# A change to a kernel

A Trainium2 kernel in raw Bass. Each change is traced through the code before it is run; then its result is given, and at the end why.

## The inputs

From the reference program:

~~~python
kernel_name = 'mk_vit_tower_cls_d1_tok_img1024_r4_2eb281'
~~~

The reference program's inputs, by name, type and shape:

~~~text
x: float32 [16, 3, 256, 256]
cls_tok: float32 [1, 1, 256]
L0_attn_in_proj_w: float32 [768, 256]
L0_attn_in_proj_b: float32 [768]
L0_attn_out_w: float32 [256, 256]
L0_attn_out_b: float32 [256]
L0_ffn_w1: float32 [1024, 256]
L0_ffn_conv_w: float32 [1024, 1, 3]
L0_ffn_conv_b: float32 [1024]
L0_ffn_w2: float32 [256, 1024]
~~~

## The kernel

This version passes the check below. Parts that the changes do not touch are left out, as marked.

~~~python
from contextlib import ExitStack
import concourse.bass as bass
from concourse import mybir
ALU = mybir.AluOpType
ACT = mybir.ActivationFunctionType
AX = mybir.AxisListType.X
F32 = mybir.dt.float32
F16 = mybir.dt.float16
BF16 = mybir.dt.bfloat16
I32 = mybir.dt.int32
I16 = mybir.dt.int16
P = 128
B, CH, H, W = 16, 3, 256, 256
D = 256
S = H + 1
TOPK = 27
SCALE_SLOTS = ((), (), (0, 1), (2, 3), (4, 5, 6), (7,), (8,), (), (9, 10), (11, 12, 13), (14, 15), ())
TAKE_SLOTS = ((), (), (), (0, 1), (2, 3), (4, 5, 6), (7,), (), (8,), (9, 10), (11, 12, 13), (14, 15))
SILU_SLOTS = (6, 9)
TILE_SLOTS = tuple((2 * k, 2 * k + 1) for k in range(8)) + ((),)
TAIL_SILU = (5, 8)
GB = 4
GROUPS = B // GB
BLK = P // GB
ROWS = H // BLK
ROW9 = ROWS + 1
PAIRS = ROWS // 2
PADW = W + 2
SLOTS = 32
HEADS, HD = 16, 16
HEADS_HALF = HEADS // 2
FF = 1024
FT = FF // P
DT = D // P
HI_MASK = -4096
MASK_8 = -65536
MASK_16 = -256
GRID = 2.0 ** 11
STEP = 2.0 ** 12
ROUND = 1.5 * 2.0 ** 23
TINY = 1e-36
EPS = 1e-5
C_IDENT, C_IOTA, C_MEAN, C_MEANC, C_ONES = 0, 128, 256, 384, 512
C_MASKH = 640
C_COL = C_MASKH + HEADS_HALF
K_TINY, K_ROWBASE, K_KEEP, K_FIRST, K_EPS, K_NROUND = range(6)
C_WIDTH = C_COL + 6
# ... lines 48 to 66 left out
class Chain:
    def __init__(self, eng, sem, base=0, lag=0):
        self.eng, self.sem, self.base, self.lag, self.n = eng, sem, base, lag, 0
    def __call__(self, ins):
        self.n += 1
        ins.then_inc(self.sem, 1)
        if self.n > self.lag:
            self.eng.wait_ge(self.sem, self.base + self.n - self.lag)
    def all(self):
        self.eng.wait_ge(self.sem, self.base + self.n)
    def row(self, f):
        if f == 1:
            self.all()
def tower_kernel(nc, x, cls_tok, w_in, b_qk, b_v, w_out, b_out, w1, conv_w, conv_b, w2, const, out):
    U_STEPS = 60
    NORM_STEPS = 50
    G_STEPS = 40
    TILE_STEPS = 30
    QUANT_STEPS = FT
    IMG_IN = 16 * 2 * GB * CH
    FIRST_IN = 16 * GB * CH
    OUT_DONE = 16 * (GB + 1)
    with ExitStack() as ctx:
        def sb(name, shape, dt=F32):
            return ctx.enter_context(nc.sbuf_tensor(name, shape, dt))
        def sem(name):
            return ctx.enter_context(nc.semaphore(name))
        psum = ctx.enter_context(nc.psum_tensor("psum", [P, 8 * 512], F32))
# ... lines 95 to 100 left out
        def col(k, n=P):
            return cst[0:n, C_COL + k:C_COL + k + 1]
        img = sb("img", [P, CH, ROWS + 2, PADW])
# ... lines 104 to 116 left out
        wscale = sb("wscale", [P, 2])
        e9 = sb("e9", [P, ROW9])
        small = sb("small", [P, 16, ROW9])
        small2 = sb("small2", [P, 3, ROW9])
        token = sb("token", [P, 8, ROW9])
        onehot = sb("onehot", [P, ROW9, P])
        onehotT = sb("onehotT", [P, ROW9, P])[:, :, :]
        slot9 = sb("slot9", [P, ROW9])
        xT = sb("xT", [P, DT, GB, S])
        topk = sb("topk", [GB, 6, S])
        best = sb("best", [GB, 4, 8])
        cnt = sb("cnt", [GB, 2])
        clsslot = sb("clsslot", [GB, BLK])
        red = sb("red", [P, ROW9, 30])
        def arena(name, words):
            mem, used = sb(name, [P, words]), [0]
            def take(n):
                used[0] += n
                assert used[0] <= words, (name, used)
                return mem[:, used[0] - n:used[0]]
            def again():
                used[0] = 0
            return take, again
        take, again = arena("arena1", 18 * CH * W)
        tmp = [[take(CH * W).rearrange("p (c w) -> p c w", c=CH) for _ in range(7)] for _ in range(2)]
        edge = take(4 * CH * W).rearrange("p (r c w) -> p r c w", r=4, c=CH)
        sh16 = sb("sh16", [P, 2, CH, W], F16)
        again()
        ln = [take(ROW9 * D).rearrange("p (r w) -> p r w", w=D) for _ in range(4)]
        fmax = take(ROW9 * P).rearrange("p (j b r) -> p j b r", j=ROW9, b=GB)
        s2B = fmax
        again()
        ydw_odd = take(FT * S).rearrange("p (t n) -> p t n", t=FT)
        take, again = arena("arena2", FT * ROW9 * P)
# ... lines 151 to 160 left out
        V = take(2 * 2 * D).rearrange("p (f t n) -> p f t n", f=2, t=2)
# ... lines 162 to 171 left out
        def fq_tile(t):
            room = f4[:, t - 1, :, :, :].rearrange("p j b r -> p (j b r)") if t else xT.rearrange("p t b n -> p (t b n)")
            return room[:, 0:ROW9 * P // 2].bitcast(BF16)
# ... lines 175 to 190 left out
        nident, n2ident = onehot[:, 0, :], onehot[:, 1, :]
        def stencil_parts(region):
            base, cut = region * 1024, 2
            return [(psum[:, base + a * W:base + b * W], a, b) for a, b in ((0, cut), (cut, CH))]
        def stencil_sum(region):
            return psum[:, region * 1024:region * 1024 + CH * W].rearrange("p (c w) -> p c w", c=CH)
        EDGE_ORDER = (0, 2, 1, 3, 4, 5, 6, 7, 8, 9)
        def short(a):
            return a.bitcast(I16)[:, :, 0:W]
        ones_row = topk[:, 5, :]
        def y_row(j):
            return y8[:, j, :] if j < ROWS else ycls[:, 0, :]
        e_dram = nc.dram_tensor("e_dram", [P, ROWS], F32).ap()
        s_dram = nc.dram_tensor("s_dram", [P, ROWS], F32).ap()
        c_dram = nc.dram_tensor("c_dram", [P, 1], F32).ap()
        ec_dram = nc.dram_tensor("ec_dram", [1, 1], F32).ap()
        table_in = sem("table_in")
        const_in = sem("const_in")
        w1_in, w2_in = sem("w1_in"), sem("w2_in")
# ... lines 210 to 215 left out
        vstep_u = sem("vstep_u"); vstep = sem("vstep"); vstep0 = sem("vstep0")
        maxsq = sem("maxsq"); squares2 = sem("squares2")
        gpad_zero = sem("gpad_zero")
        vnorm = sem("vnorm"); vtiles = sem("vtiles"); vquant = sem("vquant")
        h_saved = sem("h_saved")
        diagonals = sem("diagonals")
        conv_psum = sem("conv_psum"); conv_taken = sem("conv_taken")
        weights_in = sem("weights_in")
        vcls_psum = sem("vcls_psum"); sum2 = sem("sum2"); mean2 = sem("mean2")
        gy_ready = sem("gy_ready"); gx_ready = sem("gx_ready"); mags = sem("mags")
        edge_moved = sem("edge_moved")
        maxima = sem("maxima"); recips = sem("recips")
        quot = sem("quot")
        ratio = sem("ratio"); hisq = sem("hisq")
        arg = sem("arg"); halfrecip = sem("halfrecip")
        root16 = sem("root16"); root16sq = sem("root16sq")
        rstep = sem("rstep"); rstepsq = sem("rstepsq")
        root_in = sem("root_in"); root_seed = sem("root_seed")
        wabs = sem("wabs"); wsum = sem("wsum")
        root2 = sem("root2")
# ... lines 236 to 265 left out
        def load_rows(queue, g, b, lo, hi_, landed):
            block_rows, first = (slice(0, BLK), lo) if lo < ROWS else (slice(1, BLK + 1), lo - ROWS)
            src = x[bass.ds((g * GB + b) * CH, CH), block_rows, first:first + hi_ - lo, :].rearrange("c p r w -> p c r w")
            for c in range(CH):
                queue.dma_start(img[b * BLK:(b + 1) * BLK, c, lo:hi_, :], src[:, c]).then_inc(landed, 16)
        def load_images(queue, g):
            for b in range(GB):
                load_rows(queue, g, b, 0, ROWS, img_in)
                load_rows(queue, g, b, ROWS, ROWS + 2, img_in)
        block = ctx.enter_context(nc.Block())
        @block.sync
        def _(sp):
            def load_weights():
                sp.dma_start(win[:, :, :], w_in.rearrange("(t p) n -> p t n", p=P)).then_inc(weights_in, 16)
                sp.dma_start(wout[:, :, :], w_out.rearrange("(t p) n -> p t n", p=P)).then_inc(weights_in, 16)
# ... lines 281 to 292 left out
            sp.dma_start(bin_col[:, :], b_qk).then_inc(const_in, 16)
            sp.dma_start(bv_row[:, :], b_v[0:1, :].to_broadcast([P, D])).then_inc(const_in, 16)
            sp.dma_start(bo_row[:, :], b_out[0:1, :].to_broadcast([P, D])).then_inc(const_in, 16)
            sp.dma_start(cw[:, :, :], conv_w).then_inc(const_in, 16)
            sp.dma_start(cb[:, :], conv_b).then_inc(const_in, 16)
            def group(g, first=False, last=False):
                if first:
                    sp.wait_ge(stencil_psum, 4 * PAIRS)
                elif not last:
                    sp.wait_ge(gx_ready, g * (2 * PAIRS))
                if not last:
                    load_images(sp, g + 1)
                if not first:
                    sp.wait_ge(f_ready, g * GB)
                    load_weights()
                if first:
                    sp.wait_ge(e_ready, 1)
                    sp.dma_start(ec_dram, e9[0:1, ROWS:ROW9]).then_inc(e_out, 16)
                    sp.wait_ge(e_out, 16)
                    sp.dma_start(topk[:, 0, 0:1], ec_dram.to_broadcast([GB, 1])).then_inc(erow_in, 16)
                sp.wait_ge(e_ready, g + 1)
                sp.dma_start(e_dram, e9[:, 0:ROWS]).then_inc(e_out, 16)
                sp.wait_ge(e_out, g * 16 + 32)
                sp.dma_start(topk[:, 0, 1:S], e_dram.rearrange("(b r) j -> b (r j)", b=GB)).then_inc(erow_in, 16)
                if not first:
                    store(g - 1)
                sp.wait_ge(slots_ready, g + 1)
                sp.dma_start(s_dram.rearrange("(b r) j -> b (r j)", b=GB), topk[:, 4, 1:S]).then_inc(slots_out, 16)
                if not first:
                    sp.wait_ge(out_done, g * OUT_DONE)
# ... lines 323 to 326 left out
            def store(g):
                sp.wait_ge(out_ready, g + 1)
                for b in range(GB):
                    sp.dma_start(out[bass.ds(g * GB + b, 1), 1:S, :].rearrange("o (p r) d -> (o p) r d", r=ROWS),
                                 out9[b * BLK:(b + 1) * BLK, 0:ROWS, :]).then_inc(out_done, 16)
                sp.dma_start(out[bass.ds(g * GB, GB), 0, :], out9[0:P:BLK, ROWS, :]).then_inc(out_done, 16)
            group(0, first=True)
            with sp.Fori(1, GROUPS - 1) as g:
                group(g)
            group(GROUPS - 1, last=True)
            store(GROUPS - 1)
            sp.wait_ge(out_done, GROUPS * OUT_DONE)
        @block.gpsimd
        def _(pool):
            nc.gpsimd.memset(gpad[:, :, :], 0.0).then_inc(gpad_zero, 1)
            nc.gpsimd.memset(ones_row, 1.0).then_inc(ones_set, 1)
        @block.vector
        def _(dve):
            v = nc.vector
            settled = [0]
            def settle():
                settled[0] += 1
                v.memset(idle[:, settled[0]:settled[0] + 1], 0.0)
            def bc(a, n):
                return a.unsqueeze(2).to_broadcast([a.shape[0], a.shape[1], n])
            def hi(out_, in_, mask=HI_MASK):
                return v.tensor_scalar(out_.bitcast(I32), in_.bitcast(I32), mask, None, ALU.bitwise_and)
            def tt(o, a, b, op):
                return v.tensor_tensor(o, a, b, op)
            def stt(o, a, s, b, op0, op1):
                return v.scalar_tensor_tensor(out=o, in0=a, scalar=s, in1=b, op0=op0, op1=op1)
            def ordered_sum(step, rows, src, width, o, ready=None):
# ... lines 359 to 394 left out
            def rows_of(rows):
                return [a[:, 0:rows, :] for a in ln]
            def norm_mean(step, rows):
                mean = small[:, 0, 0:rows]
                ordered_sum(step, rows, h9[:, 0:rows, :], 16, mean)
                step(v.tensor_scalar(mean, mean, -1.0 / D, None, ALU.mult))
            def norm_variance(step, rows, n_root):
                d, q = rows_of(rows)[0:2]
                mean, var = small[:, 0, 0:rows], small[:, 1, 0:rows]
                for j in range(rows):
                    v.tensor_scalar(d[:, j, :], h9[:, j, :], mean[:, j:j + 1], None, ALU.add).then_inc(d_ready, 1)
                dve.wait_ge(squares, n_root)
                ordered_sum(step, rows, q, 8, var)
                v.tensor_scalar(var, var, 1.0 / D, EPS, ALU.mult, ALU.add).then_inc(root_in, 1)
            def norm_rows(step, rows, n_root, before_y=None):
# ... lines 410 to 412 left out
                def rows_stt(o, a, s, b, op1):
                    for j in range(rows):
                        ins = stt(o[:, j, :], a[:, j, :], s[:, j:j + 1], b[:, j, :], ALU.mult, op1)
                    step(ins)
# ... lines 417 to 432 left out
                for j in range(rows):
                    stt(y_row(j), d[:, j, :], nrsd[:, j:j + 1], q16[:, j, :], ALU.mult, ALU.add).then_inc(y_ready, 1)
                dve.wait_ge(squares, n_root + 1)
                ordered_sum(step, rows, q, 8, ssq, root_in)
                exact_root(step, ssq, e9[:, 0:rows], n_root + 1, e_ready)
            def px(row, w):
                return img[:, :, bass.ds(row, 1), w:w + W].rearrange("p c o w -> p c (o w)")
            def edge_row(o, row):
                return stt(o, px(row, 1), 2.0, px(row, 0), ALU.mult, ALU.add)
            def hypotenuse(u, n2, i, slot, gx, gy):
                F = range(2)
                slot(0)
                for f in F:
                    mx = tmp[f][2]
                    dve.wait_ge(mags, n2 + f + 1)
                    tt(mx, gx[f], gy[f], ALU.max).then_inc(maxima, 1)
                for f in F:
                    mn = tmp[f][3]
                    u(tt(mn, gx[f], gy[f], ALU.min))
                for f in F:
                    mx, mn, mh = tmp[f][2:5]
                    dve.wait_ge(maxima, n2 + f + 1)
                    u(hi(mh, mx))
                for f in F:
# ... lines 457 to 459 left out
                for f in F:
                    a, b, mx, mn, mh, ml, t = tmp[f]
                    dve.wait_ge(recips, n2 + f + 1)
                    u(tt(b, mx, t, ALU.mult))
                for f in F:
                    nt, b, mx, mn, mh, ml, t = tmp[f]
                    u(stt(nt, b, -2.0, t, ALU.add, ALU.mult))
                for f in F:
                    nt, q, mx, mn = tmp[f][0:4]
                    u.row(f)
                    stt(short(q), mn, -GRID, nt, ALU.mult, ALU.mult).then_inc(quot, 1)
                slot(2)
                for f in F:
                    nt, q, mx, mn, mh, ml, t = tmp[f]
                    dve.wait_ge(quot, n2 + f + 1)
                    u(stt(t, short(q), 1.0 / GRID, mh, ALU.mult, ALU.mult))
                for f in F:
# ... lines 477 to 487 left out
                for f in F:
                    nt, q, mx, r, mh, ml, t = tmp[f]
                    u.row(f)
                    stt(r, t, -GRID, short(q), ALU.mult, ALU.add).then_inc(ratio, 1)
                slot(3)
                for f in F:
                    nl, q, mx, r, hsq, qr, t = tmp[f]
                    dve.wait_ge(ratio, n2 + f + 1)
                    u(tt(nl, short(q), r, ALU.subtract))
                for f in F:
# ... lines 498 to 503 left out
                for f in F:
                    nl, b, mx, r, hsq, qr, t = tmp[f]
                    dve.wait_ge(hisq, n2 + f + 1)
                    u.row(f)
                    stt(b, hsq, GRID * GRID, t, ALU.add, ALU.subtract).then_inc(arg, 1)
                slot(5)
                for f in F:
                    rsq, b, mx, y0 = tmp[f][0:4]
                    dve.wait_ge(halfrecip, n2 + f + 1)
                    stt(sh16[:, f], b, 2.0, y0, ALU.mult, ALU.mult).then_inc(root16, 1)
                slot(6)
                for f in F:
                    rsq, b = tmp[f][0:2]
                    dve.wait_ge(root16sq, n2 + f + 1)
                    u(tt(rsq, b, rsq, ALU.subtract))
                for f in F:
                    rsq, b, mx, y0, x1 = tmp[f][0:5]
                    u.row(f)
                    stt(short(x1), rsq, STEP, y0, ALU.mult, ALU.mult).then_inc(rstep, 1)
                for f in F:
                    rsq, b, mx, y0, x1, xsq, t = tmp[f]
                    dve.wait_ge(rstep, n2 + f + 1)
                    u(stt(t, short(x1), 2.0 / STEP, sh16[:, f], ALU.mult, ALU.mult))
                for f in F:
                    rsq, t = tmp[f][0], tmp[f][6]
                    u(tt(rsq, rsq, t, ALU.subtract))
                for f in F:
                    x1, xsq, s1 = tmp[f][4:7]
                    u(stt(s1, short(x1), 1.0 / STEP, sh16[:, f], ALU.mult, ALU.add))
                slot(7)
                for f in F:
                    rsq, xsq = tmp[f][0], tmp[f][5]
                    dve.wait_ge(rstepsq, n2 + f + 1)
                    u(tt(rsq, rsq, xsq, ALU.subtract))
                for f in F:
# ... lines 539 to 546 left out
                slot(8)
                for f in F:
                    rsq, t = tmp[f][0], tmp[f][6]
                    u(tt(t[:, 0, :], rsq[:, 0, :], rsq[:, 1, :], ALU.add))
                for f in F:
                    rsq, t = tmp[f][0], tmp[f][6]
                    u(tt(h9[:, bass.ds(2 * i + f, 1), :].rearrange("p o w -> p (o w)"), t[:, 0, :], rsq[:, 2, :], ALU.add))
            def magnitude_rows(g, i, slot):
                n2 = (g * PAIRS + i) * 2
                u = Chain(dve, vstep_u, ((g - 1) * PAIRS + i) * U_STEPS, lag=1)
                F = range(2)
                for f in F:
                    u(edge_row(edge[:, 2 + f], 2 * i + f + 2))
                for f in F:
                    gy = tmp[f][1]
                    u(tt(gy, px(2 * i + f, 2), edge[:, 2 + f], ALU.subtract))
                for f in F:
                    gy = tmp[f][1]
                    u(tt(gy, edge[:, f], gy, ALU.add))
                for f in F:
                    gy = tmp[f][1]
                    u.row(f)
                    tt(gy, gy, px(2 * i + f + 2, 2), ALU.subtract).then_inc(gy_ready, 1)
                slot(-2)
                for f in F:
                    u(stt(tmp[f][0], px(2 * i + f + 1, 2), 2.0, px(2 * i + f, 0), ALU.mult, ALU.subtract))
                for f in F:
                    u(stt(tmp[f][2], px(2 * i + f + 1, 0), -2.0, px(2 * i + f, 2), ALU.mult, ALU.add))
                slot(-1)
                for f in F:
                    u(tt(tmp[f][2], tmp[f][2], px(2 * i + f + 2, 0), ALU.subtract))
                for f in F:
                    u(tt(tmp[f][0], tmp[f][0], tmp[f][2], ALU.add))
                for f in F:
                    u.row(f)
                    tt(tmp[f][0], tmp[f][0], px(2 * i + f + 2, 2), ALU.add).then_inc(gx_ready, 1)
                hypotenuse(u, n2, i, slot, [t[0] for t in tmp], [t[1] for t in tmp])
                u.all()
                dve.wait_ge(edge_moved, n2 - 2 * PAIRS + 2)
                settle()
                assert u.n == U_STEPS, u.n
            def stencil_inputs(rows):
                for r in rows:
                    if r >= 2:
                        dve.wait_ge(stencil_psum, 2 * r - 3)
                    edge_row(edge[:, (r + 2) % 4], r + 2).then_inc(edges_out, 1)
                    if r >= 2:
                        dve.wait_ge(stencil_psum, 2 * r - 2)
                    stt(lead[:, r % 2], px(r + 1, 2), 2.0, px(r, 0), ALU.mult, ALU.subtract).then_inc(leads_out, 1)
            def first_group(u):
                dve.wait_ge(table_in, 16)
# ... lines 598 to 600 left out
                for r in range(2):
                    edge_row(edge[:, r], r).then_inc(edges_out, 1)
                    stencil_inputs([r])
                for i in range(PAIRS):
                    def feed(k, i=i):
                        if k == 1 and i < PAIRS - 1:
                            if i == 0:
                                dve.wait_ge(img_in, IMG_IN)
                            stencil_inputs((2 * i + 2, 2 * i + 3))
# ... lines 610 to 636 left out
            def hidden_maxima(gf, b):
                dve.wait_ge(f_ready, gf * GB + b + 1)
                return v.tensor_reduce(fmax[:, :, bass.ds(b, 1), :].rearrange("p j o r -> p j (o r)"),
                                       f4[:, :, :, bass.ds(b, 1), :].rearrange("p t j o r -> p j (o r) t"), AX, ALU.max,
                                       apply_absolute_value=True)
            def ffn_quantize(step, gf, batches, meanwhile_1, meanwhile_2):
                am, sc, dq = small2[:, 0, :], small2[:, 1, :], small2[:, 2, :]
                for b in batches:
                    ins = hidden_maxima(gf, b)
                ins.then_inc(fmax_ready, 1)
                meanwhile_1()
                for k in range(3):
                    dve.wait_ge(fmaxT_psum, gf * 3 + k + 1)
                    bank = (T0, T1, C0)[k]
                    nr = (4, 4, 1)[k]
                    v.tensor_reduce(am[:, 4 * k:4 * k + nr], bank[:, 0:nr * P].rearrange("p (r n) -> p r n", n=P),
                                    AX, ALU.max).then_inc(fmaxT_taken, 1)
                dve.wait_ge(fmaxT_taken, gf * 3 + 3)
                step(v.tensor_scalar(am, am, 1e-5, None, ALU.max))
                step(v.reciprocal(sc, am))
                step(v.tensor_scalar(sc, sc, 127.0, None, ALU.mult))
                step(v.tensor_scalar(dq, am, alpha[:, 1:2], None, ALU.mult))
                tt(onehot[:, :, :], ident.unsqueeze(1).to_broadcast([P, ROW9, P]), bc(sc, P), ALU.mult).then_inc(diag2_ready, 1)
                meanwhile_2()
                dve.wait_ge(row2_taken, gf * 3 + 3)
                u = Chain(dve, vquant, gf * QUANT_STEPS, lag=1)
                f3 = f4.rearrange("p t j b r -> p t (j b r)")
                for t in range(FT + 1):
                    if t < FT:
                        u(tt(f3[:, t, :], f3[:, t, :], s2B.rearrange("p j b r -> p (j b r)"), ALU.mult))
                    else:
                        u.all()
                    if t > 0:
                        if t > 1:
                            dve.wait_ge(fq_ready, gf * FT + t - 1)
                        v.tensor_scalar(fq_tile(t - 1), f3[:, t - 1, :], ROUND, ROUND,
                                        ALU.add, ALU.subtract).then_inc(fq_ready, 1)
                assert u.n == QUANT_STEPS, u.n
# ... lines 675 to 711 left out
            def slots_to_onehots(step, g):
                dve.wait_ge(slot9_in, g * 32 + 32)
                step(tt(onehot[:, :, :], iota.unsqueeze(1).to_broadcast([P, ROW9, P]), bc(slot9[:, :], P), ALU.is_equal))
                v.tensor_scalar(onecls, onehot[:, ROWS, :], col(K_FIRST), None, ALU.mult).then_inc(onehot_ready, 1)
            def selected_tokens(step, g):
                dve.wait_ge(qtok_psum, g + 1)
                v.tensor_copy(qtokT, C0[:, 0:DT * P].rearrange("p (t n) -> p t n", t=DT)).then_inc(qtok_taken, 1)
            def values(step, g, b):
                dve.wait_ge(v_psum, g * GB + b + 1)
                tt(V[:, b % 2], B0[:, :].rearrange("p (t n) -> p t n", t=2),
                   bv_row[:, :].unsqueeze(1).to_broadcast([P, 2, D]), ALU.add).then_inc(v_taken, 1)
# ... lines 723 to 732 left out
            def score_maxima(step, g, b):
                nb = g * GB + b
                for hg in range(4):
                    dve.wait_ge(score_psum, nb * 4 + hg + 1)
                    ins = v.tensor_reduce(sm[:, 0, hg:hg + 1], (C0, C1, T0, T1)[hg][:, 0:S], AX, ALU.max, negate=True)
                step(ins)
                v.tensor_scalar(sm[:, 1, :], sm[:, 0, :], 0.25, None, ALU.mult).then_inc(score_max, 1)
            def attention_weights(step, g, b):
                nb = g * GB + b
                dve.wait_ge(exps, nb * 4 + 4)
                step(v.reciprocal(sm[:, 3, :], sm[:, 2, :]))
                for hg in range(4):
                    v.tensor_scalar(attn[:, hg, :], attn[:, hg, :], sm[:, 3, hg:hg + 1], None, ALU.mult).then_inc(attn_ready, 1)
# ... lines 746 to 755 left out
            def attend(step, g):
                dve.wait_ge(osel_psum, g + 1)
                step(stt(osel, A0[:, 0:D], col(K_KEEP), bo_row[:, :], ALU.mult, ALU.add))
                dve.wait_ge(mean_psum, g + 1)
                stt(osel, A1[:, 0:D], 1.0 / S, osel, ALU.mult, ALU.add).then_inc(osel_ready, 1)
                for k in range(5):
                    dve.wait_ge(res_psum, g * 5 + k + 1)
                    r0, r1 = 2 * k, min(2 * k + 2, ROW9)
                    tt(out9[:, r0:r1, :], (A1, B0, B1, C0, C1)[k][:, 0:(r1 - r0) * D].rearrange("p (r n) -> p r n", n=D),
                       out9[:, r0:r1, :], ALU.add).then_inc(res_taken, 1)
                z = ln[0]
                total, nmean, sq, rms, rstd, am, sc, dq = (token[:, k, :] for k in range(8))
                dve.wait_ge(sum2, g + 1)
                v.tensor_scalar(nmean, total, -1.0 / D, None, ALU.mult).then_inc(mean2, 1)
                dve.wait_ge(mean2, g + 1)
                for row in range(ROW9):
                    ins = v.tensor_scalar(z[:, row, :], out9[:, row, :], nmean[:, row:row + 1], None, ALU.add)
                step(ins)
                step(v.tensor_reduce(am, z, AX, ALU.max, apply_absolute_value=True))
                dve.wait_ge(root2, g + 1)
                step(v.reciprocal(rstd, rms))
                step(tt(am, am, rstd, ALU.mult))
                step(v.tensor_scalar(am, am, 1e-5, None, ALU.max))
                step(v.reciprocal(sc, am))
                step(stt(sc, sc, 127.0, rstd, ALU.mult, ALU.mult))
                step(v.tensor_scalar(dq, am, alpha[:, 0:1], None, ALU.mult))
                for row in range(ROW9):
                    ins = v.tensor_scalar(z[:, row, :], z[:, row, :], sc[:, row:row + 1], ROUND, ALU.mult, ALU.add)
                step(ins)
                for row in range(ROW9):
                    ins = v.tensor_scalar(zs[:, row, :], z[:, row, :], ROUND, dq[:, row:row + 1], ALU.subtract, ALU.mult)
                ins.then_inc(zs_ready, 1)
                dve.wait_ge(zs_ready, g + 1)
            def norm_tokens(step, g, rows, before_y=None):
                norm_rows(step, rows, g * 2 + 1, before_y)
                dve.wait_ge(e_ready, g + 1)
            def first_rows(step, g):
                dve.wait_ge(img_in, g * IMG_IN + IMG_IN)
                for f in range(2):
                    step(edge_row(edge[:, f], f))
                settle()
            def slots_0(step, g):
                def slot(k):
                    if k == -2:
                        select(step, g)
                    if k == -1:
                        values(step, g, 0)
                        slots_to_onehots(step, g)
                    if k == 0: selected_tokens(step, g)
                    if k == 1: queries(step, g, 0)
                    if k == 2: score_maxima(step, g, 0)
                    if k == 3:
                        attention_weights(step, g, 0)
                        values(step, g, 1)
                        queries(step, g, 1)
                    if k == 6: context(step, g, 0)
                    if k == 7: score_maxima(step, g, 1)
                    if k == 8:
                        attention_weights(step, g, 1)
                        values(step, g, 2)
                        queries(step, g, 2)
                        dve.wait_ge(h_saved, g + 1)
                return slot
            def slots_1(step, g):
                def slot(k):
                    if k == -1: context(step, g, 1)
                    if k == 1: score_maxima(step, g, 2)
                    if k == 2:
                        attention_weights(step, g, 2)
                        values(step, g, 3)
                        queries(step, g, 3)
                    if k == 4: context(step, g, 2)
                    if k == 5: score_maxima(step, g, 3)
                    if k == 7: attention_weights(step, g, 3)
                    if k == 8: context(step, g, 3)
                return slot
# ... lines 832 to 851 left out
            with dve.Fori(1, GROUPS) as g:
                gl = g - 1
                norm_step = Chain(dve, vnorm, g * NORM_STEPS - 1)
                step = Chain(dve, vstep, gl * G_STEPS)
                first_rows(norm_step, g)
                magnitude_rows(g, 0, slots_0(step, gl))
                magnitude_rows(g, 1, slots_1(step, gl))
                attend(step, gl)
                settle()
                with dve.Fori(0, 2) as j:
                    magnitude_rows(g, 2 + j, lambda k: None)
                ffn_quantize(step, gl, range(GB), lambda: norm_mean(norm_step, ROWS),
                             lambda: norm_variance(norm_step, ROWS, g * 2 + 1))
                norm_tokens(norm_step, g, ROWS, lambda: dve.wait_ge(o_psum, gl * 5 + 5))
                ffn_result(step, gl)
                assert (norm_step.n, step.n) == (NORM_STEPS, G_STEPS), (norm_step.n, step.n)
            gl = GROUPS - 1
            step = Chain(dve, vstep, gl * G_STEPS)
            values(step, gl, 0)
# ... lines 871 to 894 left out
        def _(act):
            s = nc.scalar
            def norm_squares(src, ready, g, rows):
                before = g * ROWS + (ROW9 - rows)
                for j in range(rows):
                    act.wait_ge(ready, before + j + 1)
                    ins = s.activation(ln[1][:, j, :], src(j), ACT.Square)
                ins.then_inc(squares, 1)
            def norm_roots(g, rows):
                act.wait_ge(root_in, g * 2 + 1)
                s.activation(small[:, 2, 0:rows], small[:, 1, 0:rows], ACT.Sqrt).then_inc(root_seed, 1)
                norm_squares(y_row, y_ready, g, rows)
                act.wait_ge(root_in, g * 2 + 2)
                s.activation(e9[:, 0:rows], small[:, 6, 0:rows], ACT.Sqrt).then_inc(root_seed, 1)
            def magnitude_rows(g, i, slot):
                n2 = (g * PAIRS + i) * 2
                F = range(2)
                for f in F:
                    b = tmp[f][1]
                    act.wait_ge(gy_ready, n2 - 2 * PAIRS + f + 1)
                    s.activation(b, b, ACT.Abs)
                for f in F:
                    s.activation(edge[:, f], edge[:, 2 + f], ACT.Copy).then_inc(edge_moved, 1)
                slot(-2)
                slot(-1)
                for f in F:
                    a = tmp[f][0]
                    act.wait_ge(gx_ready, n2 - 2 * PAIRS + f + 1)
                    s.activation(a, a, ACT.Abs).then_inc(mags, 1)
                hypotenuse(n2, slot)
            def hypotenuse(n2, slot):
                F = range(2)
                slot(0)
                for f in F:
                    mx, t = tmp[f][2], tmp[f][6]
                    act.wait_ge(maxima, n2 + f + 1)
                    s.activation(t, mx, ACT.Square).then_inc(maxsq, 1)
                for f in F:
                    t = tmp[f][6]
                    act.wait_ge(maxsq, n2 + f + 1)
                    s.activation(t, t, ACT.Abs_reciprocal_sqrt, bias=col(K_TINY)).then_inc(recips, 1)
                slot(1)
                slot(2)
                for f in F:
                    q, hsq = tmp[f][1], tmp[f][4]
                    act.wait_ge(ratio, n2 + f + 1)
                    s.activation(hsq, short(q), ACT.Square).then_inc(hisq, 1)
                slot(3)
                slot(4)
                for f in F:
                    b, y0 = tmp[f][1], tmp[f][3]
                    act.wait_ge(arg, n2 + f + 1)
                    s.activation(y0, b, ACT.Abs_reciprocal_sqrt, scale=4.0).then_inc(halfrecip, 1)
                slot(5)
                for f in F:
                    rsq = tmp[f][0]
                    act.wait_ge(root16, n2 + f + 1)
                    s.activation(rsq, sh16[:, f], ACT.Square).then_inc(root16sq, 1)
                slot(6)
                for f in F:
                    x1, xsq = tmp[f][4:6]
                    act.wait_ge(rstep, n2 + f + 1)
                    s.activation(xsq, short(x1), ACT.Square, scale=1.0 / STEP).then_inc(rstepsq, 1)
                slot(7)
                slot(8)
                slot(9)
            def magnitudes(i):
                for f in range(2):
# ... lines 963 to 965 left out
                    act.wait_ge(stencil_psum, 2 * r + 1)
                    s.activation(mag_y[:, f], stencil_sum(2 * r % 4), ACT.Abs).then_inc(mags_y, 1)
                    act.wait_ge(stencil_psum, 2 * r + 2)
                    s.activation(mag_x[:, f], stencil_sum((2 * r + 1) % 4), ACT.Abs).then_inc(mags, 1)
            def silu(gf, b, half, yd=ydw):
                fb = f4[:, :, :, bass.ds(b, 1), :].rearrange("p t j o r -> p t j (o r)")
                s.activation(fb[:, :, 0:ROWS, :], yd[:, :, 1:S].rearrange("p t (r j) -> p t j r", j=ROWS), ACT.Silu)
                s.activation(fb[:, :, ROWS, :], yd[:, :, 0:1].to_broadcast([P, FT, BLK]), ACT.Silu).then_inc(f_ready, 1)
                act.wait_ge(f_ready, gf * GB + b + 1)
                s.activation(idle[:, half:half + 1], clsT[:, 0:1], ACT.Copy)
            def ffn_take(gf, j, k):
                nt = (gf * GB + 2 * j) * FT
                for i in SCALE_SLOTS[k + 2]:
                    if i >= 4:
                        act.wait_ge(conv_psum, nt + i - 3)
                    act.wait_ge(g_psum, nt + i + 1)
                    s.activation(gpad[:, i % 4, 1:S + 1], (A0, A1, B0, B1)[i % 4][:, 0:S], ACT.Copy).then_inc(gd_ready, 1)
                if SILU_SLOTS[0] == k:
                    act.wait_ge(conv_taken, nt + FT)
                    silu(gf, 2 * j, 0)
                for i in TAKE_SLOTS[k + 2]:
                    t = i % FT
                    act.wait_ge(conv_psum, nt + i + 1)
                    s.activation(ydw[:, t, :], (C0, C1, T0, T1)[i % 4][:, 0:S], ACT.Identity,
                                 bias=cb[:, t:t + 1]).then_inc(conv_taken, 1)
                if SILU_SLOTS[1] == k:
                    act.wait_ge(conv_taken, nt + 2 * FT)
                    silu(gf, 2 * j + 1, 1)
            def tap_diagonals(g):
                act.wait_ge(zT_psum, g * 5 + 5)
                for t in range(FT):
                    for k in range(3):
                        ins = s.activation(diagonal(t, k), ident, ACT.Identity, scale=cw[:, t, k:k + 1])
                ins.then_inc(diagonals, 1)
# ... lines 1000 to 1010 left out
            def ffn_scales(gf):
                for k in range(3):
                    nr = (4, 4, 1)[k]
                    act.wait_ge(row2_psum, gf * 3 + k + 1)
                    s.activation(s2B[:, 4 * k:4 * k + nr, :, :].rearrange("p j b r -> p (j b r)"),
                                 (B0, B1, C1)[k][:, 0:nr * P], ACT.Copy).then_inc(row2_taken, 1)
            def weight_means():
                for k, raw in enumerate((stage, stage2)):
                    act.wait_ge((w1_in, w2_in)[k], 16)
                    if k > 0:
                        act.wait_ge(wabs, k)
                    s.activation(wwork, raw, ACT.Abs, accum_out=alpha[:, k:k + 1]).then_inc(wabs, 1)
            def quantize_weights():
                act.wait_ge(wscale_ready, 1)
                for k, raw in enumerate((stage, stage2)):
                    s.activation(raw, raw, ACT.Copy, bias=ROUND, scale=wscale[:, k:k + 1]).then_inc(wrounded, 1)
                for k, (raw, dst) in enumerate(((stage, w1q), (stage2, w2q))):
                    act.wait_ge(wrounded, k + 1)
                    s.activation(dst.rearrange("p t n -> p (t n)"), raw, ACT.Sign, bias=col(K_NROUND)).then_inc(wq_ready, 1)
# ... lines 1030 to 1050 left out
            def keys(g, b):
                for t in range(DT):
                    act.wait_ge(k_psum, (g * GB + b) * 2 + t + 1)
                    s.activation(kT[:, b % 2, t, :], (A0, A1)[t][:, 0:S], ACT.Identity,
                                 bias=bin_col[:, DT + t:DT + t + 1]).then_inc(k_taken, 1)
            def exponentials(g, b):
                act.wait_ge(score_max, g * GB + b + 1)
                for hg in range(4):
                    s.activation(attn[:, hg, :], (C0, C1, T0, T1)[hg][:, 0:S], ACT.Exp, scale=0.25,
                                 bias=sm[:, 1, hg:hg + 1], accum_out=sm[:, 2, hg:hg + 1]).then_inc(exps, 1)
            def weights_transposed(g, b):
                nb = g * GB + b
                for f in range(2):
                    act.wait_ge(attnT_psum, nb * 3 + f + 1)
                    s.activation(attnT[:, f, :, :], (C0, C1)[f][:, :].rearrange("p (t n) -> p t n", t=2),
                                 ACT.Copy).then_inc(attnT_taken, 1)
                act.wait_ge(attnT_psum, nb * 3 + 3)
                s.activation(attnT2[0:1, :, :].rearrange("p f n -> p (f n)"), B1[0:1, :], ACT.Copy).then_inc(attnT_taken, 1)
            def save_tokens(g):
                act.wait_ge(slot9_in, g * 32 + 32)
                s.activation(out9[:, :, :], h9[:, :, :], ACT.Copy).then_inc(h_saved, 1)
            def attend(g):
                total, nmean, sq, rms = (token[:, k, :] for k in range(4))
                for k in range(5):
                    act.wait_ge(res_taken, g * 5 + k + 1)
                    for row in range(2 * k, min(2 * k + 2, ROW9)):
                        ins = s.activation(ln[1][:, row, :], out9[:, row, :], ACT.Copy, accum_out=total[:, row:row + 1])
                ins.then_inc(sum2, 1)
                act.wait_ge(mean2, g + 1)
                for row in range(ROW9):
                    ins = s.activation(ln[2][:, row, :], out9[:, row, :], ACT.Square, bias=nmean[:, row:row + 1],
                                       accum_out=sq[:, row:row + 1])
                ins.then_inc(squares2, 1)
                act.wait_ge(squares2, g + 1)
                s.activation(rms, sq, ACT.Sqrt, scale=1.0 / D, bias=col(K_EPS)).then_inc(root2, 1)
                for i in range(4):
                    t, k = i // 2, i % 2
                    act.wait_ge(zT_psum, g * 5 + i + 1)
                    s.activation(zT[:, t, :, 1:S].rearrange("p b (r j) -> p j b r", j=ROWS)[:, 4 * k:4 * k + 4],
                                 (T0, T1, B0, B1)[i][:, :].rearrange("p (j b r) -> p j b r", j=4, b=GB),
                                 ACT.Copy).then_inc(zT_taken, 1)
                act.wait_ge(zT_psum, g * 5 + 5)
                for t in range(DT):
                    ins = s.activation(zT[:, t, :, 0:1], A0[:, t * P:(t + 1) * P:BLK].unsqueeze(2), ACT.Copy)
                ins.then_inc(zT_taken, 1)
            def slots_0(g):
                def slot(k):
                    if k == -2: keys(g, 0)
                    if k == 0: queries(g)
                    if k == 2: exponentials(g, 0)
                    if k == 3: keys(g, 1)
                    if k == 4: weights_transposed(g, 0)
                    if k == 6: save_tokens(g)
                    if k == 7: exponentials(g, 1)
                    if k == 8:
                        weights_transposed(g, 1)
                        keys(g, 2)
                return slot
            def slots_1(g):
                def slot(k):
                    if k == 1: exponentials(g, 2)
                    if k == 2: weights_transposed(g, 2)
                    if k == 3: keys(g, 3)
                    if k == 6: exponentials(g, 3)
                    if k == 8: weights_transposed(g, 3)
                return slot
# ... lines 1117 to 1126 left out
            for t in range(DT):
                act.wait_ge(clsT_psum, t + 1)
                s.activation(clsT[:, t:t + 1], (A0, A1)[t][:, 0:1], ACT.Copy).then_inc(clsT_taken, 1)
            tokens_transposed(0)
            with act.Fori(1, GROUPS) as g:
                gl = g - 1
                magnitude_rows(g, 0, slots_0(gl))
                magnitude_rows(g, 1, slots_1(gl))
                attend(gl)
                tap_diagonals(gl)
                with act.Fori(0, 2) as j:
                    magnitude_rows(g, 2 + j, lambda k: ffn_take(gl, j, k))
                norm_squares(lambda j: ln[0][:, j, :], d_ready, g, ROWS)
                ffn_scales(gl)
                norm_roots(g, ROWS)
                tokens_transposed(g)
            gl = GROUPS - 1
            keys(gl, 0)
            queries(gl)
            for b in range(GB):
# ... lines 1147 to 1158 left out
        def _(pe):
            mm = nc.tensor.matmul
            tr = nc.tensor.transpose
            def px(row, w, a, b):
                return img[:, a:b, row, w:w + W]
            def stencil(r):
# ... lines 1165 to 1177 left out
                if r >= 2:
                    pe.wait_ge(mags, r - 1)
                for weight, first, last, src in (
                        (ident, True, False, lambda a, b: px(r, 2, a, b)),
# ... lines 1182 to 1285 left out
            def mean_of_tokens(g):
                for j in range(ROW9):
                    m = C_MEAN if j < ROWS else C_MEANC
                    ins = mm(A1[:, 0:D], cst[:, m:m + P], y_row(j), start=(j == 0), stop=(j == ROWS))
                ins.then_inc(mean_psum, 1)
# ... lines 1291 to 1372 left out
def build(nc, arrays):
    def inp(name, shape):
        return nc.dram_tensor(name, shape, F32, kind="ExternalInput").ap()
    args = [inp(n, a.shape) for n, a in arrays.items()]
    out = nc.dram_tensor("out", (B, S, D), F32, kind="ExternalOutput").ap()
    tower_kernel(nc, *args, out)
# ... lines 1379 to 1383 left out
    def lay(a, shape=None, t=False):
        a = np.asarray(a)
        a = a.T if t else a.reshape(shape)
        return np.ascontiguousarray(a)
    def bordered(a):
        full = np.zeros((B * CH, H + ROWS, PADW), np.float32)
        full[:, 1:H + 1, 1:W + 1] = np.asarray(a).reshape(B * CH, H, W)
        return full.reshape(B * CH, BLK + 1, ROWS, PADW)
# ... lines 1392 to 1410 left out
~~~

## The check

Each version is built for the chip and then run in the instruction-level simulator with its race detector on. The run must end, and the outputs must be finite and agree with the reference within bounds. A version can fail by a data race, a semaphore race, a deadlock, NaN or inf, wrong values, a read of memory that it has not written, or a refusal by the build. The simulator fills memory that was never written with NaN and refuses most reads of bytes that still belong to an earlier tile.

## Change 1, to the kernel above

~~~diff
--- before.py
+++ after.py
@@ -79,6 +79,7 @@
             self.all()
 def tower_kernel(nc, x, cls_tok, w_in, b_qk, b_v, w_out, b_out, w1, conv_w, conv_b, w2, const, out):
     U_STEPS = 60
+    CARRIED_STEPS = 54
     NORM_STEPS = 50
     G_STEPS = 40
     TILE_STEPS = 30
@@ -123,7 +124,10 @@
         onehotT = sb("onehotT", [P, ROW9, P])[:, :, :]
         slot9 = sb("slot9", [P, ROW9])
         xT = sb("xT", [P, DT, GB, S])
-        topk = sb("topk", [GB, 6, S])
+        nrows_mem = sb("nrows_mem", [P, 2 * CH * W])
+        nrows = nrows_mem[:, :].rearrange("p (f c w) -> p f c w", f=2, c=CH)
+        topk = nrows_mem[0:GB, 0:5 * S].rearrange("p (k n) -> p k n", k=5)
+        ones_row = sb("ones_row", [GB, S])[:, :]
         best = sb("best", [GB, 4, 8])
         cnt = sb("cnt", [GB, 2])
         clsslot = sb("clsslot", [GB, BLK])
@@ -197,7 +201,6 @@
         EDGE_ORDER = (0, 2, 1, 3, 4, 5, 6, 7, 8, 9)
         def short(a):
             return a.bitcast(I16)[:, :, 0:W]
-        ones_row = topk[:, 5, :]
         def y_row(j):
             return y8[:, j, :] if j < ROWS else ycls[:, 0, :]
         e_dram = nc.dram_tensor("e_dram", [P, ROWS], F32).ap()
@@ -223,7 +226,8 @@
         weights_in = sem("weights_in")
         vcls_psum = sem("vcls_psum"); sum2 = sem("sum2"); mean2 = sem("mean2")
         gy_ready = sem("gy_ready"); gx_ready = sem("gx_ready"); mags = sem("mags")
-        edge_moved = sem("edge_moved")
+        carried = sem("carried"); neg_rows = sem("neg_rows"); neg_edges = sem("neg_edges")
+        gy_sums = [sem("gy_sums_0"), sem("gy_sums_1")]
         maxima = sem("maxima"); recips = sem("recips")
         quot = sem("quot")
         ratio = sem("ratio"); hisq = sem("hisq")
@@ -300,6 +304,8 @@
                     sp.wait_ge(stencil_psum, 4 * PAIRS)
                 elif not last:
                     sp.wait_ge(gx_ready, g * (2 * PAIRS))
+                    for f in range(2):
+                        sp.wait_ge(gy_sums[f], g * (48 * (PAIRS - 1)))
                 if not last:
                     load_images(sp, g + 1)
                 if not first:
@@ -340,6 +346,25 @@
         def _(pool):
             nc.gpsimd.memset(gpad[:, :, :], 0.0).then_inc(gpad_zero, 1)
             nc.gpsimd.memset(ones_row, 1.0).then_inc(ones_set, 1)
+            def carried_gy(g, i):
+                at = ((g - 1) * (PAIRS - 1) + i - 1) * 48
+                count = ((g - 1) * (PAIRS - 1) + i) * 2
+                for f in range(2):
+                    pool.wait_ge(neg_rows, count - 1 + f)
+                    if i < PAIRS - 1:
+                        pool.wait_ge(neg_edges, ((g - 1) * (PAIRS - 2) + i) * 2 - 1 + f)
+                    else:
+                        pool.wait_ge(carried, count - 1 + f)
+                    pool.dma_start(tmp[f][1], nrows[:, f], accum_op=ALU.add).then_inc(gy_sums[f], 16)
+                for f in range(2):
+                    pool.wait_ge(gy_sums[f], at + 16)
+                    pool.dma_start(tmp[f][1], edge[:, (2 * i + f) % 4], accum_op=ALU.add).then_inc(gy_sums[f], 16)
+                for f in range(2):
+                    pool.wait_ge(gy_sums[f], at + 32)
+                    pool.dma_start(tmp[f][1], img[:, :, 2 * i + f + 2, 2:2 + W], accum_op=ALU.add).then_inc(gy_sums[f], 16)
+            for g in range(1, GROUPS):
+                for i in range(1, PAIRS):
+                    carried_gy(g, i)
         @block.vector
         def _(dve):
             v = nc.vector
@@ -439,6 +464,8 @@
                 return img[:, :, bass.ds(row, 1), w:w + W].rearrange("p c o w -> p c (o w)")
             def edge_row(o, row):
                 return stt(o, px(row, 1), 2.0, px(row, 0), ALU.mult, ALU.add)
+            def negative_edge_row(o, row):
+                return stt(o, px(row, 1), -2.0, px(row, 0), ALU.mult, ALU.subtract)
             def hypotenuse(u, n2, i, slot, gx, gy):
                 F = range(2)
                 slot(0)
@@ -520,6 +547,7 @@
                     rsq, b, mx, y0, x1 = tmp[f][0:5]
                     u.row(f)
                     stt(short(x1), rsq, STEP, y0, ALU.mult, ALU.mult).then_inc(rstep, 1)
+                slot(6.5)
                 for f in F:
                     rsq, b, mx, y0, x1, xsq, t = tmp[f]
                     dve.wait_ge(rstep, n2 + f + 1)
@@ -553,20 +581,28 @@
                     u(tt(h9[:, bass.ds(2 * i + f, 1), :].rearrange("p o w -> p (o w)"), t[:, 0, :], rsq[:, 2, :], ALU.add))
             def magnitude_rows(g, i, slot):
                 n2 = (g * PAIRS + i) * 2
-                u = Chain(dve, vstep_u, ((g - 1) * PAIRS + i) * U_STEPS, lag=1)
+                steps = U_STEPS if i == 0 else CARRIED_STEPS
+                u = Chain(dve, vstep_u, (g - 1) * (U_STEPS + (PAIRS - 1) * CARRIED_STEPS) +
+                          (U_STEPS + (i - 1) * CARRIED_STEPS if i else 0), lag=1)
                 F = range(2)
-                for f in F:
-                    u(edge_row(edge[:, 2 + f], 2 * i + f + 2))
-                for f in F:
-                    gy = tmp[f][1]
-                    u(tt(gy, px(2 * i + f, 2), edge[:, 2 + f], ALU.subtract))
-                for f in F:
-                    gy = tmp[f][1]
-                    u(tt(gy, edge[:, f], gy, ALU.add))
-                for f in F:
-                    gy = tmp[f][1]
-                    u.row(f)
-                    tt(gy, gy, px(2 * i + f + 2, 2), ALU.subtract).then_inc(gy_ready, 1)
+                def with_carry(k):
+                    slot(k)
+                    if k == 6.5 and i < PAIRS - 1:
+                        for f in F:
+                            edge_row(tmp[f][1], 2 * i + f + 4).then_inc(carried, 1)
+                if i == 0:
+                    for f in F:
+                        u(negative_edge_row(edge[:, 2 + f], f + 2))
+                    for f in F:
+                        gy = tmp[f][1]
+                        u(tt(gy, px(f, 2), edge[:, 2 + f], ALU.add))
+                    for f in F:
+                        gy = tmp[f][1]
+                        u(tt(gy, gy, edge[:, f], ALU.subtract))
+                    for f in F:
+                        gy = tmp[f][1]
+                        u.row(f)
+                        tt(gy, gy, px(f + 2, 2), ALU.subtract).then_inc(gy_ready, 1)
                 slot(-2)
                 for f in F:
                     u(stt(tmp[f][0], px(2 * i + f + 1, 2), 2.0, px(2 * i + f, 0), ALU.mult, ALU.subtract))
@@ -580,11 +616,10 @@
                 for f in F:
                     u.row(f)
                     tt(tmp[f][0], tmp[f][0], px(2 * i + f + 2, 2), ALU.add).then_inc(gx_ready, 1)
-                hypotenuse(u, n2, i, slot, [t[0] for t in tmp], [t[1] for t in tmp])
+                hypotenuse(u, n2, i, with_carry, [t[0] for t in tmp], [t[1] for t in tmp])
                 u.all()
-                dve.wait_ge(edge_moved, n2 - 2 * PAIRS + 2)
                 settle()
-                assert u.n == U_STEPS, u.n
+                assert u.n == steps, u.n
             def stencil_inputs(rows):
                 for r in rows:
                     if r >= 2:
@@ -792,7 +827,7 @@
             def first_rows(step, g):
                 dve.wait_ge(img_in, g * IMG_IN + IMG_IN)
                 for f in range(2):
-                    step(edge_row(edge[:, f], f))
+                    step(negative_edge_row(edge[:, f], f))
                 settle()
             def slots_0(step, g):
                 def slot(k):
@@ -858,7 +893,7 @@
                 magnitude_rows(g, 1, slots_1(step, gl))
                 attend(step, gl)
                 settle()
-                with dve.Fori(0, 2) as j:
+                for j in range(2):
                     magnitude_rows(g, 2 + j, lambda k: None)
                 ffn_quantize(step, gl, range(GB), lambda: norm_mean(norm_step, ROWS),
                              lambda: norm_variance(norm_step, ROWS, g * 2 + 1))
@@ -909,19 +944,32 @@
             def magnitude_rows(g, i, slot):
                 n2 = (g * PAIRS + i) * 2
                 F = range(2)
-                for f in F:
-                    b = tmp[f][1]
-                    act.wait_ge(gy_ready, n2 - 2 * PAIRS + f + 1)
-                    s.activation(b, b, ACT.Abs)
-                for f in F:
-                    s.activation(edge[:, f], edge[:, 2 + f], ACT.Copy).then_inc(edge_moved, 1)
+                if i == 0:
+                    for f in F:
+                        b = tmp[f][1]
+                        act.wait_ge(gy_ready, g * 2 - 1 + f)
+                        s.activation(b, b, ACT.Abs)
                 slot(-2)
                 slot(-1)
+                if i > 0:
+                    for f in F:
+                        b = tmp[f][1]
+                        act.wait_ge(gy_sums[f], g * (48 * (PAIRS - 1)) - 48 * (PAIRS - 1 - i))
+                        s.activation(b, b, ACT.Abs)
                 for f in F:
                     a = tmp[f][0]
                     act.wait_ge(gx_ready, n2 - 2 * PAIRS + f + 1)
                     s.activation(a, a, ACT.Abs).then_inc(mags, 1)
-                hypotenuse(n2, slot)
+                def with_carry(k):
+                    slot(k)
+                    if k == 6 and i < PAIRS - 1:
+                        for f in F:
+                            s.activation(nrows[:, f], img[:, :, 2 * i + f + 2, 2:2 + W], ACT.Copy, scale=-1.0).then_inc(neg_rows, 1)
+                    if k == 7 and i < PAIRS - 2:
+                        for f in F:
+                            act.wait_ge(carried, g * (2 * (PAIRS - 1)) - 2 * (PAIRS - 1 - i) + f + 1)
+                            s.activation(edge[:, (2 * i + f) % 4], tmp[f][1], ACT.Copy, scale=-1.0).then_inc(neg_edges, 1)
+                hypotenuse(n2, with_carry)
             def hypotenuse(n2, slot):
                 F = range(2)
                 slot(0)
@@ -1134,7 +1182,7 @@
                 magnitude_rows(g, 1, slots_1(gl))
                 attend(gl)
                 tap_diagonals(gl)
-                with act.Fori(0, 2) as j:
+                for j in range(2):
                     magnitude_rows(g, 2 + j, lambda k: ffn_take(gl, j, k))
                 norm_squares(lambda j: ln[0][:, j, :], d_ready, g, ROWS)
                 ffn_scales(gl)
~~~

### Trace

1. The hunks, in diff order.
   - `CARRIED_STEPS = 54` is added beside `U_STEPS = 60`.
   - `topk` becomes a view of `nrows_mem` [P, 1536], with five rows on partitions 0 to 3. `nrows` is the same bytes on 128 partitions, and `ones_row` gets its own buffer.
   - `edge_moved` goes; `carried`, `neg_rows`, `neg_edges` and two `gy_sums` arrive.
   - sync: `load_images` also waits for `gy_sums`.
   - gpsimd: `carried_gy` issues three accumulating DMAs per f into `tmp[f][1]`, for g 1 to 3 and i 1 to 3.
   - vector: `negative_edge_row`, a `slot(6.5)`, carried edge rows written to `tmp[f][1]`, the gy block only for i = 0, the `edge_moved` wait removed, and `Fori(0, 2)` unrolled.
   - scalar: Abs of gy is moved after slot(-1) for i > 0, negated rows are written at k = 6, negated edges at k = 7, and the loop is unrolled.

2. Constants: ROWS = 256/32 = 8, PAIRS = 4, ROW9 = 9. A pair with i > 0 drops four loops of two; three of them held two chained `u` calls each, so 60 − 6 = 54. Bases per group: 0, 60, 114, 168, and the next group starts at 60 + 3·54 = 222. These agree with the `Chain` base expression.

3. Arithmetic. The old value is (E(r) + (p(r) − E(r+2))) − p(r+2). For i = 1 the new one starts from `edge_row(tmp[f][1], 2*i+f+4)` of pair 0, E(4+f), and adds −p(2+f), then `edge[(2*i+f)%4]`, which is `edge[2+f]` = −E(2+f), then p(4+f). That is the exact negation in the same order, and Abs removes the sign. For i = 2, `edge[f]` holds −E(4+f), written by the scalar engine in pair 0. For i = 3, `edge[2+f]` holds −E(6+f), from pair 1. The values agree.

4. Are the pool waits countable? At g = 1, i = 1, `count` is 2: `neg_rows` 1 and 2, `neg_edges` 1 and 2, then `gy_sums[f]` 16 and 32, and the third DMA raises it to 48. At i = 3, `carried` is 5 and 6, which pair 2 supplies. At g = 3, i = 3, `at` = 384, and the scalar wait is 3·144 = 432 = 384 + 48. Within one `carried_gy` call the second and third accumulates each wait for the full count of the one before on their own semaphore, as the Trainium skill's DMA page requires for accumulates on the same bytes. Issue from gpsimd is the legal engine for an accumulate. The counts close.

5. Does slot 6.5 overwrite a `b` still wanted? The subtraction `u(tt(rsq, b, rsq, ...))` is complete at `u.row(1)`, and the scalar reads of `tmp[f][1]` were waited for through `hisq` and `halfrecip`. Lines 539 to 546 are left out, so a later use there is not assumed.

6. `topk` sharing. At pair 0, k = 6, the scalar engine runs `save_tokens` first, which waits `slot9_in`; the DMA chain behind that semaphore is partly in left-out lines. Column 0 is a further question: `topk[:, 0, 0:1]` is loaded only under `if first:`, and `nrows[:, 0]` covers words 0 to 767 on partitions 0 to 3. From group 1's selection on, the class score is therefore a negated pixel, unless a left-out line reloads it. Whether that alters the chosen 27 depends on `select` and the inputs, both unseen. It remains a possible wrong value.

7. What else lives where `tmp[f][1]` lives between pairs? The value now has to survive from slot 6.5 of pair i to the Abs of pair i+1. `tmp` and `ln` come from `arena1`, with `again()` between, so both start at word 0.
   - `tmp[0][1]` is words 768 to 1535; `tmp[1][1]` is words 8·768 = 6144 to 6911.
   - `ln[k]` has 9·256 = 2304 words: `ln[0]` 0 to 2303, `ln[1]` 2304 to 4607, `ln[2]` 4608 to 6911.
   
   So `ln[0]` rows 3 to 5 are exactly `tmp[0][1]`, and `ln[2]` rows 6 to 8 are exactly `tmp[1][1]`. `edge` starts at 14·768 = 10752 and is outside `ln`.

8. Who uses `ln` between pairs? On vector the order is `magnitude_rows(g, 1, ...)`, `attend(step, gl)`, `settle()`, then pairs 2 and 3. `attend` has `z = ln[0]` and writes `z[:, row, :]` for rows 0 to 8 three times over: subtract mean, scale and round. On scalar, `attend(gl)` writes `ln[2][:, row, :]` with Square. Previously nothing in `tmp[f][1]` outlived a pair, so this sharing was harmless.

9. By hand for g = 1, i = 1: at slot 6.5 vector writes E(6) into words 768 to 1535 and increments `carried`. Scalar at k = 6 writes `nrows`, and at k = 7 negates the edge and raises `neg_edges` to 3 and 4. Pool, in `carried_gy(1, 2)`, has `count` = 4, waits `neg_rows` 3 and `neg_edges` ((0)·2+2)·2−1 = 3, and issues its read-modify-write DMAs into `tmp[0][1]`. Vector meanwhile finishes pair 1 and enters `attend`, whose waits are `osel_psum`, `mean_psum`, `res_psum`, `sum2`, `mean2` and `root2`.

10. Does any of these order the DMAs against `z`? The `gy_sums` waits are on pool itself, on sync before a load, and on scalar inside pairs 1 to 3, of which the one that covers these DMAs is inside pair 2, which comes after scalar's own `attend`. Vector's `settle()` is only a memset on its own queue. The pool waits name nothing that `attend` raises. Neither direction is ordered: the DMA may land before, among or after the three writes of `z`. The same holds for scalar's Square writes to `ln[2]` against `gy_sums[1]`'s DMAs. Left-out PE lines could not make pool wait, because its waits are all printed.

11. Even in a lucky order the carried E(6) is destroyed by `z`, so gy of rows 4 and 5 would be wrong too. Between pairs 0 and 1, and 2 and 3, no `attend` intervenes; `ffn_take` writes `gpad` and `ydw`, whose placement is not printed.

12. Ranking. The unordered writes of the accumulating DMAs and `attend` to the same arena words occur in every group from g = 1 on every schedule, and the detector should meet them during the run. Wrong values from the clobbered carry would show only at the final comparison, and the class-score column is a weaker second. The forecast is a data race.

Verdict before the run: it fails with a data race (chance of passing: 4 in 100).

### Result

The version failed with a data race.

~~~text
RaceCondition: Single-core race (core 0)
WRITE(arena1) without proper synchronization with prior op WRITE(arena1) that updates gy_sums_0 to 80, but this WRITE only waited on gy_sums_0 >= 48. The prior op is SDMA packets on SWDGE queue 0 (qPoolDynamic) engines 0,1,2,3,4,5,6,7,8,9,10,11,12,13,14,15 (#8 on engine 0).
Prior Instruction I-404 :  PL DMACopy wait:S[gy_sums_0]>=64 out=[dt.float32@arena1_set+768:[[13824, 128], [1, 768]]] in=[dt.float32@arena1_set+10752:[[13824, 128], [1, 768]]] queue=qPoolDynamic mode=Copy oob_is_err=True cce_op=AluOpType.add single_packet=False ant_dge_precooked=False  update:S[gy_sums_0]+=16
Current Instruction I-2158 : DVE TensorScalarPtr out=[dt.float32@arena1_set+768:[[13824, 128], [1, 256]]] in=[dt.float32@out9_set+768:[[2304, 128], [1, 256]], dt.float32@token_set+12:[[72, 128], [1, 1]]] op0=AluOpType.add reverse0=False op1=AluOpType.bypass reverse1=False apply_transpose=False is_tensor_scalar_addr=False is_scalar_tensor_tensor=False is_tensor_tensor_scan=False negate_second_output=False 
~~~

## Trying a fix

Steps 7 to 10 found it: I-404, group 1's pair-2 edge add into `arena1` word 768, raises `gy_sums_0` to 80; I-2158 is `attend`'s first `z` row 3 write. The carry needs words outside `ln[0:3]`. Step 6's class score needs a word outside `nrows`.

~~~diff
--- before.py
+++ after.py
@@ -125,6 +125,6 @@
         slot9 = sb("slot9", [P, ROW9])
         xT = sb("xT", [P, DT, GB, S])
-        nrows_mem = sb("nrows_mem", [P, 2 * CH * W])
-        nrows = nrows_mem[:, :].rearrange("p (f c w) -> p f c w", f=2, c=CH)
+        nrows_mem = sb("nrows_mem", [P, 1 + 2 * CH * W])
+        nrows = nrows_mem[:, 1:1 + 2 * CH * W].rearrange("p (f c w) -> p f c w", f=2, c=CH)
         topk = nrows_mem[0:GB, 0:5 * S].rearrange("p (k n) -> p k n", k=5)
         ones_row = sb("ones_row", [GB, S])[:, :]
@@ -144,4 +144,6 @@
         take, again = arena("arena1", 18 * CH * W)
         tmp = [[take(CH * W).rearrange("p (c w) -> p c w", c=CH) for _ in range(7)] for _ in range(2)]
+        tmp[0][1], tmp[1][3] = tmp[1][3], tmp[0][1]
+        tmp[1][1], tmp[1][2] = tmp[1][2], tmp[1][1]
         edge = take(4 * CH * W).rearrange("p (r c w) -> p r c w", r=4, c=CH)
         sh16 = sb("sh16", [P, 2, CH, W], F16)
~~~

The two carried buffers move to words 6912 to 8447, inside `ln[3]`, which neither printed `attend` touches; the displaced buffers live only within a pair. Word 0 of `nrows_mem` then keeps the class score. Risks: one more word per partition in an unprinted space total, a left-out user of `ln[3]` or of `tmp[f][1]` after slot 6.5, and a left-out `topk` row that must persist. These are real but moderate, so a pass is likelier than not. Chance of passing: 77 in 100.

The patched version passed the check.

The run confirms that gy carried in `ln[3]` passes the check; the patched version was not run on a chip. The patch cures the fault, adds no wait and keeps the whole change, at the price of one word per partition. The `nrows` shift was not tested alone. The cause's "needs a word outside `nrows`" assumes that no left-out line reloads the class score.

## Why change 1 failed

The deciding rule comes from the printed arena layout: words shared by `tmp` and `ln` are safe only while no value in `tmp` has to live across a write through `ln` to the same words. Before the change gy was made and used up within one pair, which protected these lines.

A chip would be harmed. Vector writes the carried rows before `attend`, and `attend` overwrites them: vector through `ln[0]`, scalar through `ln[2]`. So the carried values are lost even where the order happens to be a lucky one. The Trainium skill's DMA page also says that an accumulating DMA reads its destination and writes it later, and that nothing holds the bytes in between. A sum that lands late can therefore also overwrite a row of `z`.

The trace in hindsight. The forecast was right. Steps 7 to 10 decided it. Step 8 is false in "three times over", and step 10 repeats it in "the three writes of `z`": two loops write `z`, and the third writes `zs[:, row, :]`, whose placement is not printed. The finding does not depend on the count. Step 11 is false in blaming `z` for both rows: row 4 needs E(6), while row 5 needs E(7) in `tmp[1][1]`, which scalar's Square into `ln[2]` overwrites. Step 9's list of waits omits `zs_ready` and the `vstep` waits inside `step`. Vector raises both itself, so nothing changes.

Step 6's class-score doubt rested on left-out lines. The patched version keeps word 0 out of `nrows`, so its pass does not show whether the overwritten score would have changed the output. Step 5 left lines 539 to 546 open; the pass shows no trouble there in the simulator. The scalar writes to `ln[2]` against `gy_sums[1]`'s sums are a likely second race that no message named, and the same patch removes it.

To carry over. When a change makes a scratch value live past the phase that used it up, compute its words in a reused arena and list every buffer laid over them that is written in the longer lifetime. Then look for a wait ordering each such write against the value's DMAs, and ask whether the value survives even when ordered.
